# A change to a kernel

A Trainium2 kernel in raw Bass. Each change is traced through the code before it is run; then its result is given, and at the end why.

## The inputs

From the reference program:

~~~python
kernel_name = 'mk_flamingo_gated_d1_seqx_r8_65a035'
~~~

The reference program's inputs, by name, type and shape:

~~~text
x: float32 [4, 512, 128]
ctx_1024: float32 [4, 77, 128]
g_xattn: float32 [1]
g_ffn: float32 [1]
L0_xattn_Wq: float32 [128, 128]
L0_xattn_Wkv: float32 [256, 128]
L0_xattn_Wout: float32 [128, 128]
L0_xattn_bout: float32 [128]
L0_ffn_Wg: float32 [128, 8]
L0_ffn_W1: float32 [8, 128, 512]
L0_ffn_b1: float32 [8, 512]
L0_ffn_W2: float32 [8, 512, 128]
L0_ffn_b2: float32 [8, 128]
~~~

## The kernel

This version passes the check below. Parts that the changes do not touch are left out, as marked.

~~~python
from contextlib import ExitStack
import numpy as np
import concourse.bass as bass
from concourse import mybir
P = 128
B, S, D = 4, 512, 128
KEYS, HEADS, HD = 77, 16, 8
T = S // P
TILES = B * T
GRP = 4
GROUPS = HEADS // GRP
QD = GRP * HD
UNITS = HEADS // (2 * GRP)
HK = HEADS * KEYS
CH = -(-HK // P)
CROWS = [min(P, HK - P * c) for c in range(CH)]
H0 = [P * c // KEYS for c in range(CH)]
CHEADS = 3
VW = HD + 1
NMIN = 64
PTG = [range(0, 4), range(4, 8), range(8, CH)]
E, F, KF = 8, 512, 4
TOK = B * S
REG = TOK + P
PADROW = E * REG
ROWW = D + 1
NOWHERE = 1 << 20
NT = (2 * TOK + E * (P - 1)) // P
U = 3
# ... lines 30 to 35 left out
CW = _o
def constants():
# ... lines 38 to 48 left out
    put("ebase", np.tile(REG * np.arange(E), (P, 1)))
    put("expert", np.tile(np.arange(E), (P, 1)))
    put("le", np.tile((np.arange(E)[None, :] <= np.arange(E)[:, None]).reshape(-1), (P, 1)))
    put("tile", np.tile(np.repeat(np.arange(NT), E), (P, 1)))
    put("tile128", np.tile(P * np.arange(NT), (P, 1)))
# ... lines 54 to 56 left out
def flamingo(nc, x, ctx, g_x, g_f, wq, wkv, wout, bout, wg, w1, b1, w2, b2, cf, ci, out):
    f32, f32r, bf16, i32 = mybir.dt.float32, mybir.dt.float32r, mybir.dt.bfloat16, mybir.dt.int32
    ALU, ACT, AX = mybir.AluOpType, mybir.ActivationFunctionType, mybir.AxisListType.X
    ds = bass.ds
    PE, DVE = mybir.EngineType.PE, mybir.EngineType.DVE
    st = ExitStack()
    with st:
        sb = lambda n, s, d=f32: st.enter_context(nc.sbuf_tensor(n, s, d))
        pb = lambda n, s, d=f32: st.enter_context(nc.psum_tensor(n, s, d))
        sem = lambda n: st.enter_context(nc.semaphore(n))
        rows_dram = nc.dram_tensor("rows_by_expert", [PADROW + P, ROWW], f32, kind="Internal").ap()
        q_dram = nc.dram_tensor("q_parts_dram", [B, 2, P, S], f32, kind="Internal").ap()
        y_dram = nc.dram_tensor("expert_results", [2 * TOK, D], f32, kind="Internal").ap()
        cst = sb("cst", [P, CW])
        cint = sb("cint", [P, 2 * TILES + ROWW], i32)
        C = lambda n: cst[:, CC[n][0]:CC[n][1]]
        ident = C("ident")
# ... lines 74 to 78 left out
        tg = sb("tg", [P, 2])
        bo = sb("bo", [P, D])
        tbo = sb("tbo", [P, D])
        w1_sb = sb("w1_sb", [P, E * F])
        w2_sb = sb("w2_sb", [P, KF, E * D])
        b1_bc = sb("b1_bc", [P, E * F])
        b2_bc = sb("b2_bc", [P, E * D])
        x_sb = sb("x_sb", [P, TILES, D])
        xb = sb("xb", [P, TILES, D])
        x1 = sb("x1", [P, TILES, D])
        ctx_sb = sb("ctx_sb", [KEYS, B, D])
        ctxT = sb("ctxT", [P, 3 * KEYS])
        wk_rep = sb("wk_rep", [P, GROUPS, 4, QD])
        k_high = sb("k_high", [P, GROUPS * KEYS], f32r)
        k_rows = sb("k_rows", [P, GROUPS * KEYS], f32r)
# ... lines 94 to 102 left out
        xn = sb("xn", [P, T, D])
# ... lines 104 to 106 left out
        prob = sb("prob", [P, 2, HK])
# ... lines 108 to 133 left out
        cmp = sb("cmp", [P, 3, NT * E])
        tj = sb("tj", [P, 4, NT])
        first_row = sb("first_row", [P, NT], i32)
        offs = sb("offs", [P, 2, NT + 1], i32)
        xg = sb("xg", [P, U, ROWW])
        xgT = sb("xgT", [P, U, P])
        h1 = prob[:].rearrange("p a n -> p (a n)")[:, 0:U * F].rearrange("p (u f) -> p u f", u=U)
        hT = dif[:].rearrange("p a n -> p (a n)")[:, 0:U * F].rearrange("p (u f) -> p u f", u=U)
        yt = sb("yt", [P, U, D])
        dest = sb("dest", [P, U], i32)
        yy = kblk[:].bitcast(f32).rearrange("p b n -> p (b n)")[:, 0:TILES * 2 * D].rearrange("p (b t d) -> p b t d", b=B, t=T)
        acc, res = xb, x_sb
        sc_ps = pb("sc_ps", [P, 4, 512])
        pt_ps = pb("pt_ps", [P, 2, 512])
        o_ps = pb("o_ps", [P, 512])
        m_ps = pb("m_ps", [P, 512])
        up_ps, ht_ps = sc_ps[:, 0, :], sc_ps[:, 1, :]
        xt_ps, y_ps = pt_ps[:, 0, 0:P], pt_ps[:, 1, 0:D]
        ld_id, ld_c, ld_w, ld_g, ld_wg, ld_e = (sem(n) for n in ("ld_id", "ld_c", "ld_w", "ld_g", "ld_wg", "ld_e"))
        wout_done = sem("wout_done")
        counts_done = sem("counts_done")
        ld_x = [sem(f"ld_x{b}") for b in range(B)]
        ld_ctx = sem("ld_ctx")
# ... lines 157 to 168 left out
        m_full = sem("m_full")
# ... lines 170 to 184 left out
        tab_done = sem("tab_done")
        padded = sem("padded")
        x_tile = [sem(f"x_tile{u}") for u in range(U)]
        y_out = [sem(f"y_out{u}") for u in range(U)]
        xt_full, xt_read = sem("xt_full"), sem("xt_read")
        up_full, h_done = sem("up_full"), sem("h_done")
        ht_full, ht_read = sem("ht_full"), sem("ht_read")
        dn_full, y_done = sem("dn_full"), sem("y_done")
        exp_w = sem("exp_w")
        wts_done = sem("wts_done")
        ld_y = [sem(f"ld_y{b}") for b in range(B)]
        res_done = sem("res_done")
        stored = sem("stored")
        block = st.enter_context(nc.Block())
        def load_offs(engine, i, c, n):
            _, first = nc.values_load_multi_w_load_instructions(
                offs[0:1, 0, ds(i * U + c, n)], engines=[engine], min_val=0, max_val=(E - 1) * F,
                skip_runtime_bounds_check_because="the table holds offsets of experts alone")
            _, second = nc.values_load_multi_w_load_instructions(
                offs[0:1, 1, ds(i * U + c, n)], engines=[engine], min_val=0, max_val=(E - 1) * D,
                skip_runtime_bounds_check_because="the table holds offsets of experts alone")
            return list(zip(first, second))
        def tile(i, c):
            return i * U + c, c % U, i + c // U
        PREP = ["xn", "q", "ctx", "k", "v"]
        POST = ["attn", "out", "norm2", "xs", "logit", "route", "rank"]
        PLACE = {(0, 0): [("attn", -1)], (0, 1): [("xn", 1), ("norm1", 2)], (0, 2): [("q", 1)],
                 (1, 0): [("ctx", 1)], (1, 1): [("k", 1)], (1, 2): [("out", -1)],
                 (2, 1): [("v", 1), ("norm2", -1)], (2, 2): [("xs", -1)],
                 (3, 0): [("logit", -1)], (3, 1): [("route", -1)], (3, 2): [("rank", -1)]}
        def slot_steps(n, k):
            b, t = divmod(n, T)
            return [(s, b + at) for s, at in PLACE.get((t, k), []) if 0 <= b + at < B]
        order = [("w", 0)] + [(s, 0) for s in PREP]
        for n in range(TILES):
            for k in range(3):
                order += slot_steps(n, k)
        order += [(s, B - 1) for s in POST]
        M = {s: i + 1 for i, s in enumerate(s for s in order + [("count", 0)] if s[0] not in ("norm1", "norm2", "route"))}
        def tail(queue, e):
            row = queue.value_load(tbi[0:1, 2, e:e + 1], min_val=REG * e, max_val=REG * e + TOK)
            queue.dma_start(rows_dram[ds(row, P), :], cint[:, 2 * TILES:].bitcast(f32)).then_inc(padded, 16)
        @block.sync
        def _(sp):
            sp.dma_start(x_sb[:, 0:T, :], x[0].rearrange("(t p) d -> p t d", p=P)).then_inc(ld_x[0], 16)
            sp.dma_start(ident, cf[:, 0:P]).then_inc(ld_id, 16)
            sp.dma_start(cst[:, P:], cf[:, P:]).then_inc(ld_c, 16)
            sp.dma_start(ctx_sb[:], ctx.rearrange("b k d -> k b d")).then_inc(ld_ctx, 16)
            sp.dma_start(wg_sb[:, 0:E], wg).then_inc(ld_wg, 16)
            for b in range(1, B):
                sp.dma_start(x_sb[:, T * b:T * b + T, :], x[b].rearrange("(t p) d -> p t d", p=P)).then_inc(ld_x[b], 16)
            def spread_q(b):
                sp.wait_ge(m_read, M["q", b])
                sp.dma_start(q_dram[b].rearrange("h p s -> p h s"), q_parts[:].bitcast(f32)).then_inc(q_out, 16)
                sp.wait_ge(q_out, 16 * (b + 1))
                if b >= 2:
                    sp.wait_ge(sc_full, UNITS * T * (b - 1))
                for k in range(4):
                    sp.dma_start(q_rows[QD * k:QD * k + QD, b % 2, :, :].bitcast(f32),
                                 q_dram[b, k % 2].rearrange("(g r) s -> r g s", r=QD)).then_inc(q_in[b % 2], 16)
            spread_q(0)
            sp.dma_start(w1_sb[:].rearrange("p (e f) -> p e f", e=E), w1.rearrange("e d f -> d e f")).then_inc(ld_e, 16)
            for k in range(KF):
                sp.dma_start(w2_sb[:, k, :].rearrange("p (e d) -> p e d", e=E),
                             w2[:, k * P:k * P + P, :].rearrange("e f d -> f e d")).then_inc(ld_e, 16)
            sp.dma_start(b1_bc[:], b1.rearrange("e f -> (e f)").rearrange("(o n) -> o n", o=1).to_broadcast([P, E * F])).then_inc(ld_e, 16)
            sp.dma_start(b2_bc[:], b2.rearrange("e f -> (e f)").rearrange("(o n) -> o n", o=1).to_broadcast([P, E * D])).then_inc(ld_e, 16)
            for b in range(1, B):
                spread_q(b)
            pad = cint[:, 2 * TILES:].bitcast(f32)
            sp.wait_ge(ld_c, 32)
            sp.dma_start(rows_dram[PADROW:PADROW + P, :], pad).then_inc(padded, 16)
            sp.wait_ge(counts_done, 1)
            for e in range(0, E, 2):
                tail(sp, e)
            sp.wait_ge(tab_done, 1)
            sp.wait_ge(padded, 16 * (E + 1))
            sp.wait_ge(scat, 16 * 2 * TILES)
            def load(i, c, first):
                j, u, _ = tile(i, c)
                if not first:
                    sp.wait_ge(xt_full, j - U + 1)
                    sp.wait_ge(id_done, j - U + 1)
                row = sp.value_load(first_row[0:1, ds(j, 1)], min_val=0, max_val=PADROW)
                sp.dma_start(xg[:, u, :], rows_dram[ds(row, P), :]).then_inc(x_tile[u], 16)
            for u in range(U):
                load(0, u, True)
            with sp.Fori(0, NT // U - 1) as i:
                for c in range(U, 2 * U):
                    load(i, c, False)
            for u in range(U):
                sp.wait_ge(y_out[u], 16 * (NT // U))
            for b in range(B):
                sp.dma_start(yy[:, b, :, :], y_dram[2 * S * b:2 * S * (b + 1), :]
                             .rearrange("(t p k) d -> p t (k d)", p=P, k=2)).then_inc(ld_y[b], 16)
            for b in range(B):
                sp.wait_ge(res_done, b + 1)
                sp.dma_start(out[b].rearrange("(t p) d -> p t d", p=P), res[:, T * b:T * b + T, :]).then_inc(stored, 16)
            sp.wait_ge(stored, 16 * B)
        @block.tensor
        def _(pe):
            def use(step):
                if M[step] > 1:
                    pe.wait_ge(m_read, M[step] - 1)
            def misc(name, b):
                if name in ("norm1", "norm2", "route"):
                    return
                if name == "rank":
                    pe.wait_ge(cast_done, b + 1)
                    use((name, b))
                    r = m_ps[:, 0:T * E]
                    pe.matmul(r, upper_b[:], ohb[:].rearrange("p t e -> p (t e)"), start=True, stop=False, skip_group_check=True)
                    for k in range(1, T):
                        pe.matmul(r[:, k * E:], ones_b[:], ohb[:, 0:T - k, :].rearrange("p t e -> p (t e)"),
                                  start=False, stop=False, skip_group_check=True)
                    for k in range(T):
                        mm = pe.matmul(r[:, k * E:k * E + E], ones_b[:], carryb[:], start=False, stop=k == T - 1, skip_group_check=True)
                    mm.then_inc(m_full, 1)
                    return
                use((name, b))
                if name == "ctx":
                    if b == 0:
                        pe.wait_ge(ld_ctx, 16)
                    mm = pe.transpose(m_ps[:, 0:KEYS], ctx_sb[:, b, :], ident[0:KEYS, 0:KEYS])
                elif name == "k":
                    for g in range(GROUPS):
                        mm = pe.matmul(m_ps[:, g * KEYS:g * KEYS + KEYS], wk_rep[:, g, :, :].rearrange("p a b -> p (a b)"),
                                       ctxT[:, 0:KEYS], start=True, stop=True, skip_group_check=True)
                elif name == "v":
                    if b == 0:
                        pe.wait_ge(set_p, 3)
                    for c in range(CH):
                        o = P * c % KEYS
                        mm = pe.matmul(m_ps[0:P, c * CHEADS * HD:c * CHEADS * HD + NMIN], ctxT[:, o:o + P],
                                       wvT[:, H0[c] * HD:H0[c] * HD + NMIN], start=True, stop=True, skip_group_check=True)
                elif name in ("xn", "attn", "xs"):
                    if name == "attn":
                        pe.wait_ge(o_read, T * (b + 1))
                    else:
                        pe.wait_ge(xn_done if name == "xn" else xs_done, b + 1)
                    src = {"xn": xn, "attn": attn, "xs": xs}[name]
                    for t in range(T):
                        mm = pe.transpose(m_ps[:, t * P:t * P + P], src[:, t, :], ident)
                elif name == "q":
                    mm = pe.matmul(m_ps[:], wT[:, 0:D], xnT[:], start=True, stop=True)
                elif name == "out":
                    if b == 0:
                        pe.wait_ge(wout_done, 1)
                    for t in range(T):
                        mm = pe.matmul(m_ps[:, t * P:t * P + P], attnT[:, t * P:t * P + P], wT[:, D:], start=True, stop=True, skip_group_check=True)
                elif name == "logit":
                    if b == 0:
                        pe.wait_ge(ld_wg, 16)
                    for t in range(T):
                        mm = pe.matmul(m_ps[:, t * NMIN:t * NMIN + NMIN], xsT[:, t * P:t * P + P], wg_sb[:], start=True, stop=True, skip_group_check=True)
                mm.then_inc(m_full, 1)
            def scores(n):
                b, t = divmod(n, T)
                if t == 0:
                    pe.wait_ge(q_in[b % 2], 16 * 4 * (b // 2 + 1))
                    pe.wait_ge(k_done, b + 1)
                for u in range(UNITS):
                    i = n * UNITS + u
                    if i >= 2:
                        pe.wait_ge(sc_read, i - 1)
                    for g in range(2):
                        h = (2 * u + g) * GRP * KEYS
                        mm = pe.matmul(sc_ps[:, 2 * (i % 2) + g, 0:GRP * KEYS], q_rows[:, b % 2, 2 * u + g, t * P:t * P + P],
                                       kblk[:, b, h:h + GRP * KEYS], start=True, stop=True)
                    mm.then_inc(sc_full, 1)
            def turn_probs(n):
                pe.wait_ge(pr_done, n + 1)
                for g, cs in enumerate(PTG):
                    i = n * len(PTG) + g
                    if i >= 2:
                        pe.wait_ge(pt_read, i - 1)
                    for k, c in enumerate(cs):
                        mm = pe.transpose(pt_ps[0:CROWS[c], i % 2, k * P:k * P + P], prob[:, n % 2, c * P:c * P + CROWS[c]], ident)
                    mm.then_inc(pt_full, 1)
            def values(n):
                b, t = divmod(n, T)
# ... lines 366 to 369 left out
                for g, cs in enumerate(PTG):
                    pe.wait_ge(pt_read, n * len(PTG) + g + 1)
                    for c in cs:
                        mm = pe.matmul(o_ps[:, H0[c] * VW:H0[c] * VW + NMIN], pT[0:CROWS[c], n % 2, c * P:c * P + P],
                                       vblk[0:CROWS[c], b, c, :],
                                       start=c == 0, stop=c == CH - 1, skip_group_check=True)
                mm.then_inc(pv_done, 1)
            pe.wait_ge(ld_id, 16)
            pe.wait_ge(ld_w, 48)
            for k in range(4):
                mm = pe.transpose(m_ps[:, k * D:k * D + D], w_in[:, k, :], ident)
            mm.then_inc(m_full, 1)
            for name in PREP:
                misc(name, 0)
            scores(0)
            def slot_of(n, k):
                for step in slot_steps(n, k):
                    misc(*step)
# ... lines 388 to 398 left out
            pe.wait_ge(cast_done, B + 1)
            pe.matmul(m_ps[:, 0:E], ones_b[:], carryb[:], start=True, stop=True).then_inc(m_full, 1)
            def x_turn(i, c):
                j, u, w = tile(i, c)
                pe.wait_ge(x_tile[u], 16 * (w + 1))
                if c:
                    pe.wait_ge(xt_read, j)
                pe.transpose(xt_ps, xg[:, u, 0:D], ident).then_inc(xt_full, 1)
            def up(i, c, ex):
                j, u, w = tile(i, c)
                pe.wait_ge(xt_read, j + 1)
                if c:
                    pe.wait_ge(h_done, j)
                pe.matmul(up_ps, xgT[:, u, :], w1_sb[:, ds(ex, F)], start=True, stop=True).then_inc(up_full, 1)
            def h_turn(i, c):
                j, u, w = tile(i, c)
                pe.wait_ge(h_done, j + 1)
                for k in range(KF):
                    mm = pe.transpose(ht_ps[:, k * P:k * P + P], h1[:, u, k * P:k * P + P], ident)
                mm.then_inc(ht_full, 1)
            def down(i, c, ex):
                j, u, w = tile(i, c)
                pe.wait_ge(ht_read, j + 1)
                if c:
                    pe.wait_ge(y_done, j)
                for k in range(KF):
                    mm = pe.matmul(y_ps, hT[:, u, k * P:k * P + P], w2_sb[:, k, ds(ex, D)], start=k == 0, stop=k == KF - 1)
                mm.then_inc(dn_full, 1)
            def step(i, c, at, turn=True):
                now, before = at
                h_turn(i, c - 1)
                if turn:
                    x_turn(i, c + 1)
                up(i, c, now)
                down(i, c - 1, before)
            pe.wait_ge(tab_done, 1)
            pe.wait_ge(ld_e, 16 * (3 + KF))
            x_turn(0, 0)
            x_turn(0, 1)
            at = load_offs(PE, 0, 0, 2)
            up(0, 0, at[0][0])
            step(0, 1, at[1])
            with pe.Fori(0, NT // U - 1) as i:
                at = load_offs(PE, i, 2, U)
                for c in range(2, 2 + U):
                    step(i, c, at[c - 2])
            i = NT // U - 1
            at = load_offs(PE, i, 2, 2)
            step(i, 2, at[0], turn=False)
            h_turn(i, 2)
            down(i, 2, at[1][1])
        @block.scalar
        def _(act):
            act.dma_start(w_in[:, 0, :], wq).then_inc(ld_w, 16)
            act.dma_start(w_in[:, 1:3, :], wkv.rearrange("(k o) i -> o k i", k=2)).then_inc(ld_w, 16)
            act.dma_start(w_in[:, 3, :], wout).then_inc(ld_w, 16)
            act.dma_start(cint[:], ci).then_inc(ld_c, 16)
            act.dma_start(gates[:, 0:1], g_x.rearrange("(o n) -> o n", o=1).to_broadcast([P, 1])).then_inc(ld_g, 16)
            act.dma_start(gates[:, 1:2], g_f.rearrange("(o n) -> o n", o=1).to_broadcast([P, 1])).then_inc(ld_g, 16)
            act.dma_start(bo[:], bout.rearrange("(o n) -> o n", o=1).to_broadcast([P, D])).then_inc(ld_g, 16)
            act.wait_ge(ld_g, 48)
            act.activation(tg[:], gates[:], ACT.Tanh).then_inc(tanh_done, 1)
            def misc(name, b):
                if name not in ("k", "q", "xn", "attn", "xs", "logit"):
                    return
                act.wait_ge(m_full, M[name, b])
                if name == "k":
                    if b:
                        act.wait_ge(m_read, M["k", b - 1])
                    act.activation(k_high[:], m_ps[:, 0:GROUPS * KEYS], ACT.Copy).then_inc(k_hi, 1)
                elif name == "q":
                    if b:
                        act.wait_ge(q_out, 16 * b)
                    act.activation(q_parts[:, 0, :], m_ps[:], ACT.Copy).then_inc(q_high, 1)
                elif name == "logit":
                    if b:
                        act.wait_ge(slots_done, b)
                    act.activation(lg[:], m_ps[:, 0:T * NMIN].rearrange("p (t n) -> p t n", n=NMIN)[:, :, 0:E], ACT.Copy).then_inc(m_read, 1)
                else:
                    dst = {"xn": xnT, "attn": attnT, "xs": xsT}[name]
                    act.activation(dst[:], m_ps[:], ACT.Copy).then_inc(m_read, 1)
            def exps(n):
                act.wait_ge(sc_read, UNITS * (n + 1))
                if n >= 2:
                    act.wait_ge(pt_full, len(PTG) * (n - 1))
                act.activation(prob[:, n % 2, :], dif[:, n % 2, :], ACT.Exp).then_inc(pr_done, 1)
# ... lines 485 to 501 left out
            def slot_of(n, k):
                for step in slot_steps(n, k):
                    misc(*step)
# ... lines 505 to 516 left out
            act.activation(wts[:, 0, :], gap[:], ACT.Exp).then_inc(exp_w, 1)
            def x_copy(i, c):
                j, u, w = tile(i, c)
                act.wait_ge(xt_full, j + 1)
                if c >= U:
                    act.wait_ge(up_full, j - U + 1)
                act.activation(xgT[:, u, :], xt_ps, ACT.Copy).then_inc(xt_read, 1)
            def relu(i, c):
                j, u, w = tile(i, c)
                act.wait_ge(ht_full, j + 1)
                if c >= U:
                    act.wait_ge(dn_full, j - U + 1)
                act.activation(hT[:, u, :], ht_ps, ACT.Relu).then_inc(ht_read, 1)
            def step(i, c):
                relu(i, c - 1)
                x_copy(i, c + 1)
            x_copy(0, 0)
            x_copy(0, 1)
            for c in range(1, U + 1):
                step(0, c)
            with act.Fori(0, NT // U - 2) as i:
                for c in range(U + 1, 2 * U + 1):
                    step(i, c)
            step(NT // U - 2, U + 1)
            relu(NT // U - 2, U + 1)
            relu(NT // U - 2, U + 2)
        @block.vector
        def _(dve):
            n_d = [0]
            def do(ins):
                n_d[0] += 1
                ins.then_inc(d, 1)
                dve.wait_ge(d, n_d[0])
            def read_m(ins):
                ins.then_inc(m_read, 1)
            def stats(src, stat, mv, half, rs, seeded):
                for t in range(T):
                    last = dve.bn_stats(stat[:, t, :], src[:, t, :])
                do(last)
                for t in range(T):
                    last = dve.bn_aggr(mv[:, t, :], stat[:, t, :])
                do(last)
                v, a = guess[:, 0, :], guess[:, 1, :]
                dve.tensor_scalar(half, mv[:, :, 1], 1e-5, -0.5, ALU.add, ALU.mult)
                do(dve.tensor_scalar(v, mv[:, :, 1], 1e-5, None, ALU.add))
                do(dve.tensor_single_scalar(a.bitcast(i32), v.bitcast(i32), 1, ALU.logical_shift_right))
                dve.tensor_scalar(rs.bitcast(i32), a.bitcast(i32), -1.0, float(0x5F3759DF), ALU.mult, ALU.add).then_inc(seeded, 1)
            def normalised(dst, src, mv, rs, signal):
                for t in range(T):
                    last = dve.tensor_scalar(dst[:, t, :], src[:, t, :], mv[:, t, 0:1], rs[:, t:t + 1], ALU.subtract, ALU.mult)
                last.then_inc(signal, 1)
            def bt(a, b):
                return a[:, T * b:T * b + T]
            def stats1(b):
                dve.wait_ge(ld_x[b], 16)
                if b:
                    dve.wait_ge(seed1, b)
                stats(bt(x_sb, b), stat1, bt(mv1, b), bt(half1, b), bt(rs1, b), seed1)
            def misc(name, b):
                if name == "ctx":
                    dve.wait_ge(m_full, M[name, b])
                    for k in range(3):
                        last = dve.tensor_copy(ctxT[:, k * KEYS:k * KEYS + KEYS], m_ps[:, 0:KEYS])
                    read_m(last)
                elif name == "norm1":
                    dve.wait_ge(root1, b + 1)
                    if b:
                        dve.wait_ge(m_full, M["xn", b - 1])
                    normalised(xn, bt(x_sb, b), bt(mv1, b), bt(rs1, b), xn_done)
                elif name == "k":
# ... lines 587 to 589 left out
                    dve.scalar_tensor_tensor(k_rows[:], k_high[:].bitcast(f32), C("klow"), m_ps[:, 0:GROUPS * KEYS],
                                             ALU.mult, ALU.add).then_inc(m_read, 1)
                elif name == "q":
                    dve.wait_ge(q_high, b + 1)
                    dve.tensor_tensor(q_parts[:, 1, :], m_ps[:], q_parts[:, 0, :].bitcast(f32), ALU.subtract).then_inc(m_read, 1)
                elif name == "v":
                    dve.wait_ge(m_full, M[name, b])
                    v = vblk[:, b, :, 0:CHEADS * VW].rearrange("p c (h w) -> p c h w", w=VW)
                    read_m(dve.tensor_tensor(v[:, :, :, 0:HD], m_ps[:, 0:CH * CHEADS * HD].rearrange("p (c h w) -> p c h w", h=CHEADS, w=HD),
                                             C("vmask").rearrange("p (c h) -> p c h", c=CH).unsqueeze(3).to_broadcast([P, CH, CHEADS, HD]), ALU.mult))
                elif name == "out":
                    dve.wait_ge(m_full, M[name, b])
                    dve.wait_ge(xb_done, b + 1)
                    dve.tensor_tensor(x1[:, T * b:T * b + T, :].rearrange("p t d -> p (t d)"), m_ps[:],
                                      xb[:, T * b:T * b + T, :].rearrange("p t d -> p (t d)"), ALU.add).then_inc(m_read, 1)
                    dve.wait_ge(m_read, M[name, b])
                    if b:
# ... lines 607 to 647 left out
            def softmax(n):
                for u in range(UNITS):
                    i = n * UNITS + u
                    dve.wait_ge(sc_full, i + 1)
                    s = sc_ps[:, 2 * (i % 2):2 * (i % 2) + 2, 0:GRP * KEYS].rearrange("p g (h k) -> p g h k", k=KEYS)
                    m = smax[:, u, 0:2 * GRP].rearrange("p (g h) -> p g h", g=2)
                    do(dve.tensor_reduce(m, s, AX, ALU.max))
                    if u == 0 and n >= 2:
                        dve.wait_ge(pr_done, n - 1)
                    o = dif[:, n % 2, u * 2 * GRP * KEYS:(u + 1) * 2 * GRP * KEYS].rearrange("p (g h k) -> p g h k", g=2, k=KEYS)
                    dve.tensor_tensor(o, s, m.unsqueeze(3).to_broadcast([P, 2, GRP, KEYS]), ALU.subtract).then_inc(sc_read, 1)
            def normalise(n):
                b, t = divmod(n, T)
                dve.wait_ge(pv_done, n + 1)
                if t == 0 and b:
                    dve.wait_ge(m_full, M["attn", b - 1])
                ov = o_ps[:, 0:HEADS * VW].rearrange("p (h w) -> p h w", w=VW)
                do(dve.reciprocal(rsum[:], ov[:, :, HD]))
                dve.tensor_tensor(attn[:, t, :].rearrange("p (h w) -> p h w", w=HD), ov[:, :, 0:HD],
                                  rsum[:].unsqueeze(2).to_broadcast([P, HEADS, HD]), ALU.mult).then_inc(o_read, 1)
            do(dve.memset(carry[:], 0.0))
            do(dve.memset(offs[:], 0))
            stats1(0)
            dve.wait_ge(m_full, 1)
            dve.tensor_scalar(wT[:, 0:D], m_ps[:, 0:D], float(HD) ** -0.5, None, ALU.mult)
            dve.tensor_copy(wk_rep[:], m_ps[:, D:2 * D].rearrange("p (g r) -> p g r", g=GROUPS).unsqueeze(2).to_broadcast([P, GROUPS, 4, QD]))
            dve.tensor_copy(wvT[:, 0:D], m_ps[:, 2 * D:3 * D])
            read_m(dve.tensor_copy(wT[:, D:], m_ps[:, 3 * D:]))
            misc("norm1", 0)
            stats1(1)
            misc("q", 0)
            misc("ctx", 0)
            dve.wait_ge(ld_c, 32)
            misc("k", 0)
            dve.wait_ge(set_p, 3)
# ... lines 683 to 693 left out
            def slot_of(n, k):
                for step in slot_steps(n, k):
                    misc(*step)
# ... lines 697 to 705 left out
            dve.tensor_copy(carryb[:], carry[:]).then_inc(cast_done, 1)
            dve.wait_ge(m_full, M["count", 0])
            cnt = m_ps[:, 0:E]
            dve.tensor_tensor(tbi[:, 2, :], cnt, C("ebase"), ALU.add).then_inc(counts_done, 1)
            do(dve.tensor_scalar(tbi[:, 0, :], cnt, float(P - 1), None, ALU.add))
            do(dve.tensor_single_scalar(tbi[:, 1, :], tbi[:, 0, :], 7, ALU.logical_shift_right))
# ... lines 712 to 721 left out
            do(dve.scalar_tensor_tensor(tj[:, 2, :], tj[:, 1, :], -float(P), C("tile128"), ALU.mult, ALU.add))
            do(dve.scalar_tensor_tensor(tj[:, 3, :], tj[:, 0, :], float(REG), tj[:, 2, :], ALU.mult, ALU.add))
            dve.tensor_scalar(first_row[:], tj[:, 3, :], float(PADROW), None, ALU.min)
            dve.tensor_scalar(offs[:, 0, 0:NT], tj[:, 0, :], float(E - 1), float(F), ALU.min, ALU.mult)
            dve.tensor_scalar(offs[:, 1, 1:NT + 1], tj[:, 0, :], float(E - 1), float(D), ALU.min, ALU.mult).then_inc(tab_done, 1)
            dve.wait_ge(exp_w, 1)
            do(dve.tensor_scalar(wts[:, 1, :], wts[:, 0, :], 1.0, None, ALU.add))
            do(dve.reciprocal(wts[:, 1, :], wts[:, 1, :]))
            do(dve.tensor_scalar(wts[:, 2, :], wts[:, 1, :], tg[:, 1:2], None, ALU.mult))
            dve.tensor_tensor(wts[:, 3, :], wts[:, 0, :], wts[:, 2, :], ALU.mult).then_inc(wts_done, 1)
            dve.wait_ge(tab_done, 1)
            dve.wait_ge(ld_e, 16 * (3 + KF))
            def hidden(i, c, ex):
                j, u, w = tile(i, c)
                dve.wait_ge(up_full, j + 1)
                if c >= U:
                    dve.wait_ge(ht_full, j - U + 1)
                dve.tensor_tensor(h1[:, u, :], up_ps, b1_bc[:, ds(ex, F)], ALU.add).then_inc(h_done, 1)
            def result(i, c, ex):
                j, u, w = tile(i, c)
                dve.wait_ge(dn_full, j + 1)
                if c >= U:
                    dve.wait_ge(y_out[u], 16 * w)
                dve.tensor_tensor(yt[:, u, :], y_ps, b2_bc[:, ds(ex, D)], ALU.add).then_inc(y_done, 1)
            def step(i, c, at):
                hidden(i, c, at[0])
                result(i, c - 1, at[1])
            at = load_offs(DVE, 0, 0, U + 1)
            hidden(0, 0, at[0][0])
            for c in range(1, U + 1):
                step(0, c, at[c])
            with dve.Fori(0, NT // U - 2) as i:
                at = load_offs(DVE, i, U + 1, U)
                for c in range(U + 1, 2 * U + 1):
                    step(i, c, at[c - U - 1])
            i = NT // U - 2
            at = load_offs(DVE, i, U + 1, 3)
            step(i, U + 1, at[0])
            step(i, U + 2, at[1])
            result(i, U + 2, at[2][1])
            for b in range(B):
                dve.wait_ge(ld_y[b], 16)
                for t in range(T):
# ... lines 765 to 767 left out
                for t in range(T):
                    n = T * b + t
                    last = dve.scalar_tensor_tensor(res[:, n, :], yy[:, b, t, D:2 * D], wts[:, 3, n:n + 1], acc[:, n, :], ALU.mult, ALU.add)
                last.then_inc(res_done, 1)
        @block.gpsimd
        def _(pool):
# ... lines 774 to 777 left out
            def done(ins):
                steps[0] += 1
                ins.then_inc(p_step, 1)
                pool.wait_ge(p_step, steps[0])
            def k_block(b):
                pool.wait_ge(m_read, M["k", b])
                pool.tensor_tensor(kblk[:, b, :].rearrange("p (g h k) -> p g h k", g=GROUPS, k=KEYS),
                                   k_rows[:].bitcast(f32).rearrange("p (g k) -> p g k", g=GROUPS).unsqueeze(2).to_broadcast([P, GROUPS, GRP, KEYS]),
                                   C("kmask").unsqueeze(1).unsqueeze(3).to_broadcast([P, GROUPS, GRP, KEYS]), ALU.mult).then_inc(k_done, 1)
            def newton_root(b, seeded, half, rs, rooted):
                pool.wait_ge(seeded, b + 1)
                h, y = half[:, T * b:T * b + T], rs[:, T * b:T * b + T]
                for k in range(3):
                    done(pool.tensor_tensor(newton[:], y, y, ALU.mult))
                    done(pool.tensor_tensor(newton[:], newton[:], h, ALU.mult))
                    done(pool.tensor_scalar(newton[:], newton[:], 1.5, None, ALU.add))
                    last = pool.tensor_tensor(y, y, newton[:], ALU.mult)
                    if k < 2:
                        done(last)
                last.then_inc(rooted, 1)
                pool.wait_ge(rooted, b + 1)
            def with_bias(b):
                pool.wait_ge(ld_x[b], 16)
                pool.tensor_tensor(xb[:, T * b:T * b + T, :], x_sb[:, T * b:T * b + T, :],
                                   tbo[:].unsqueeze(1).to_broadcast([P, T, D]), ALU.add).then_inc(xb_done, 1)
# ... lines 803 to 837 left out
            def ids(i, c):
                j, u, w = tile(i, c)
                pool.wait_ge(x_tile[u], 16 * (w + 1))
                if c >= U:
                    pool.wait_ge(y_out[u], 16 * w)
                at = xg[:, u, D:ROWW].bitcast(i32)
                pool.tensor_tensor(dest[:, u:u + 1], at, cint[:, 2 * TILES:2 * TILES + 1], ALU.add).then_inc(id_done, 1)
            def y_send(i, c):
                j, u, w = tile(i, c)
                n = j + 1 if isinstance(i, int) else pool.snap(j + 1)
                pool.wait_ge(id_done, n)
                pool.wait_ge(y_done, n)
                pool.reg_add(bound, last, 1)
                pool.indirect_dma_start(out=y_dram, out_offset=bass.IndirectOffsetOnAxis(ap=dest[:, u:u + 1], axis=0),
                                        in_=yt[:, u, :], in_offset=None, bounds_check=bound, oob_is_err=False).then_inc(y_out[u], 16)
# ... lines 853 to 863 left out
_INS = ["x", "ctx_1024", "g_xattn", "g_ffn", "L0_xattn_Wq", "L0_xattn_Wkv", "L0_xattn_Wout", "L0_xattn_bout",
        "L0_ffn_Wg", "L0_ffn_W1", "L0_ffn_b1", "L0_ffn_W2", "L0_ffn_b2"]
_OUTS = [((B, S, D), "float32")]
def kernel(**inputs):
# ... lines 868 to 874 left out
    for name, a in given + list(zip(("constants", "integers"), constants())):
        arrays[f"in_{name}_dram"] = a
        args.append(nc.dram_tensor(f"in_{name}_dram", a.shape, _mybir.dt.from_np(a.dtype), kind="ExternalInput").ap())
    for i, (shape, dtype) in enumerate(_OUTS):
        dt = _mybir.dt.from_np(_np.dtype(dtype))
        args.append(nc.dram_tensor(f"out_{i}_dram", shape, dt, kind="ExternalOutput").ap())
# ... lines 881 to 884 left out
~~~

## The check

Each version is built for the chip and then run in the instruction-level simulator with its race detector on. The run must end, and the outputs must be finite and agree with the reference within bounds. A version can fail by a data race, a semaphore race, a deadlock, NaN or inf, wrong values, a read of memory that it has not written, or a refusal by the build. The simulator fills memory that was never written with NaN and refuses most reads of bytes that still belong to an earlier tile.

## Change 1, to the kernel above

~~~diff
--- before.py
+++ after.py
@@ -79,15 +79,16 @@
         tg = sb("tg", [P, 2])
         bo = sb("bo", [P, D])
         tbo = sb("tbo", [P, D])
-        w1_sb = sb("w1_sb", [P, E * F])
-        w2_sb = sb("w2_sb", [P, KF, E * D])
-        b1_bc = sb("b1_bc", [P, E * F])
-        b2_bc = sb("b2_bc", [P, E * D])
+        w1_sb = sb("w1_sb", [P, E, F + KF])
+        w1_now = sb("w1_now", [P, U, F + KF])
+        b1_in = sb("b1_in", [E * KF, P])
+        w2_sb = sb("w2_sb", [P, E, KF, D])
+        b2_bc = sb("b2_bc", [P, E, D])
         x_sb = sb("x_sb", [P, TILES, D])
         xb = sb("xb", [P, TILES, D])
         x1 = sb("x1", [P, TILES, D])
         ctx_sb = sb("ctx_sb", [KEYS, B, D])
-        ctxT = sb("ctxT", [P, 3 * KEYS])
+        ctxT = sb("ctxT", [P, B, 3, KEYS])
         wk_rep = sb("wk_rep", [P, GROUPS, 4, QD])
         k_high = sb("k_high", [P, GROUPS * KEYS], f32r)
         k_rows = sb("k_rows", [P, GROUPS * KEYS], f32r)
@@ -134,10 +135,9 @@
         cmp = sb("cmp", [P, 3, NT * E])
         tj = sb("tj", [P, 4, NT])
         first_row = sb("first_row", [P, NT], i32)
-        offs = sb("offs", [P, 2, NT + 1], i32)
+        tile_expert = sb("tile_expert", [P, NT], i32)
         xg = sb("xg", [P, U, ROWW])
         xgT = sb("xgT", [P, U, P])
-        h1 = prob[:].rearrange("p a n -> p (a n)")[:, 0:U * F].rearrange("p (u f) -> p u f", u=U)
         hT = dif[:].rearrange("p a n -> p (a n)")[:, 0:U * F].rearrange("p (u f) -> p u f", u=U)
         yt = sb("yt", [P, U, D])
         dest = sb("dest", [P, U], i32)
@@ -147,9 +147,11 @@
         pt_ps = pb("pt_ps", [P, 2, 512])
         o_ps = pb("o_ps", [P, 512])
         m_ps = pb("m_ps", [P, 512])
-        up_ps, ht_ps = sc_ps[:, 0, :], sc_ps[:, 1, :]
+        up_ps = sc_ps[:, 0:U, :]
         xt_ps, y_ps = pt_ps[:, 0, 0:P], pt_ps[:, 1, 0:D]
         ld_id, ld_c, ld_w, ld_g, ld_wg, ld_e = (sem(n) for n in ("ld_id", "ld_c", "ld_w", "ld_g", "ld_wg", "ld_e"))
+        ld_b1 = sem("ld_b1")
+        w1_ready = sem("w1_ready")
         wout_done = sem("wout_done")
         counts_done = sem("counts_done")
         ld_x = [sem(f"ld_x{b}") for b in range(B)]
@@ -188,7 +190,6 @@
         y_out = [sem(f"y_out{u}") for u in range(U)]
         xt_full, xt_read = sem("xt_full"), sem("xt_read")
         up_full, h_done = sem("up_full"), sem("h_done")
-        ht_full, ht_read = sem("ht_full"), sem("ht_read")
         dn_full, y_done = sem("dn_full"), sem("y_done")
         exp_w = sem("exp_w")
         wts_done = sem("wts_done")
@@ -196,26 +197,23 @@
         res_done = sem("res_done")
         stored = sem("stored")
         block = st.enter_context(nc.Block())
-        def load_offs(engine, i, c, n):
-            _, first = nc.values_load_multi_w_load_instructions(
-                offs[0:1, 0, ds(i * U + c, n)], engines=[engine], min_val=0, max_val=(E - 1) * F,
-                skip_runtime_bounds_check_because="the table holds offsets of experts alone")
-            _, second = nc.values_load_multi_w_load_instructions(
-                offs[0:1, 1, ds(i * U + c, n)], engines=[engine], min_val=0, max_val=(E - 1) * D,
-                skip_runtime_bounds_check_because="the table holds offsets of experts alone")
-            return list(zip(first, second))
+        def load_experts(engine, i, c, n):
+            _, v = nc.values_load_multi_w_load_instructions(
+                tile_expert[0:1, ds(i * U + c, n)], engines=[engine], min_val=0, max_val=E - 1,
+                skip_runtime_bounds_check_because="the table holds experts alone")
+            return v
         def tile(i, c):
             return i * U + c, c % U, i + c // U
-        PREP = ["xn", "q", "ctx", "k", "v"]
+        PREP = ["xn", "q", "k", "v"]
         POST = ["attn", "out", "norm2", "xs", "logit", "route", "rank"]
         PLACE = {(0, 0): [("attn", -1)], (0, 1): [("xn", 1), ("norm1", 2)], (0, 2): [("q", 1)],
-                 (1, 0): [("ctx", 1)], (1, 1): [("k", 1)], (1, 2): [("out", -1)],
+                 (1, 1): [("k", 1)], (1, 2): [("out", -1)],
                  (2, 1): [("v", 1), ("norm2", -1)], (2, 2): [("xs", -1)],
                  (3, 0): [("logit", -1)], (3, 1): [("route", -1)], (3, 2): [("rank", -1)]}
         def slot_steps(n, k):
             b, t = divmod(n, T)
             return [(s, b + at) for s, at in PLACE.get((t, k), []) if 0 <= b + at < B]
-        order = [("w", 0)] + [(s, 0) for s in PREP]
+        order = [("w", 0), ("ctx", 0), ("b1", 0)] + [(s, 0) for s in PREP]
         for n in range(TILES):
             for k in range(3):
                 order += slot_steps(n, k)
@@ -231,6 +229,7 @@
             sp.dma_start(cst[:, P:], cf[:, P:]).then_inc(ld_c, 16)
             sp.dma_start(ctx_sb[:], ctx.rearrange("b k d -> k b d")).then_inc(ld_ctx, 16)
             sp.dma_start(wg_sb[:, 0:E], wg).then_inc(ld_wg, 16)
+            sp.dma_start(b1_in[:], b1.rearrange("e (k p) -> (e k) p", k=KF)).then_inc(ld_b1, 16)
             for b in range(1, B):
                 sp.dma_start(x_sb[:, T * b:T * b + T, :], x[b].rearrange("(t p) d -> p t d", p=P)).then_inc(ld_x[b], 16)
             def spread_q(b):
@@ -243,12 +242,10 @@
                     sp.dma_start(q_rows[QD * k:QD * k + QD, b % 2, :, :].bitcast(f32),
                                  q_dram[b, k % 2].rearrange("(g r) s -> r g s", r=QD)).then_inc(q_in[b % 2], 16)
             spread_q(0)
-            sp.dma_start(w1_sb[:].rearrange("p (e f) -> p e f", e=E), w1.rearrange("e d f -> d e f")).then_inc(ld_e, 16)
+            sp.dma_start(w1_sb[:, :, 0:F], w1.rearrange("e d f -> d e f")).then_inc(ld_e, 16)
             for k in range(KF):
-                sp.dma_start(w2_sb[:, k, :].rearrange("p (e d) -> p e d", e=E),
-                             w2[:, k * P:k * P + P, :].rearrange("e f d -> f e d")).then_inc(ld_e, 16)
-            sp.dma_start(b1_bc[:], b1.rearrange("e f -> (e f)").rearrange("(o n) -> o n", o=1).to_broadcast([P, E * F])).then_inc(ld_e, 16)
-            sp.dma_start(b2_bc[:], b2.rearrange("e f -> (e f)").rearrange("(o n) -> o n", o=1).to_broadcast([P, E * D])).then_inc(ld_e, 16)
+                sp.dma_start(w2_sb[:, :, k, :], w2[:, k * P:k * P + P, :].rearrange("e f d -> f e d")).then_inc(ld_e, 16)
+            sp.dma_start(b2_bc[:].rearrange("p e d -> p (e d)"), b2.rearrange("e f -> (e f)").rearrange("(o n) -> o n", o=1).to_broadcast([P, E * D])).then_inc(ld_e, 16)
             for b in range(1, B):
                 spread_q(b)
             pad = cint[:, 2 * TILES:].bitcast(f32)
@@ -303,19 +300,22 @@
                     return
                 use((name, b))
                 if name == "ctx":
-                    if b == 0:
-                        pe.wait_ge(ld_ctx, 16)
-                    mm = pe.transpose(m_ps[:, 0:KEYS], ctx_sb[:, b, :], ident[0:KEYS, 0:KEYS])
+                    pe.wait_ge(ld_ctx, 16)
+                    for k in range(B):
+                        mm = pe.transpose(m_ps[:, k * KEYS:k * KEYS + KEYS], ctx_sb[:, k, :], ident[0:KEYS, 0:KEYS])
+                elif name == "b1":
+                    pe.wait_ge(ld_b1, 16)
+                    mm = pe.transpose(m_ps[:, 0:E * KF], b1_in[:], ident[0:E * KF, 0:E * KF])
                 elif name == "k":
                     for g in range(GROUPS):
                         mm = pe.matmul(m_ps[:, g * KEYS:g * KEYS + KEYS], wk_rep[:, g, :, :].rearrange("p a b -> p (a b)"),
-                                       ctxT[:, 0:KEYS], start=True, stop=True, skip_group_check=True)
+                                       ctxT[:, b, 0, :], start=True, stop=True, skip_group_check=True)
                 elif name == "v":
                     if b == 0:
                         pe.wait_ge(set_p, 3)
                     for c in range(CH):
                         o = P * c % KEYS
-                        mm = pe.matmul(m_ps[0:P, c * CHEADS * HD:c * CHEADS * HD + NMIN], ctxT[:, o:o + P],
+                        mm = pe.matmul(m_ps[0:P, c * CHEADS * HD:c * CHEADS * HD + NMIN], ctxT[:, b, :, :].rearrange("p r k -> p (r k)")[:, o:o + P],
                                        wvT[:, H0[c] * HD:H0[c] * HD + NMIN], start=True, stop=True, skip_group_check=True)
                 elif name in ("xn", "attn", "xs"):
                     if name == "attn":
@@ -379,7 +379,7 @@
             for k in range(4):
                 mm = pe.transpose(m_ps[:, k * D:k * D + D], w_in[:, k, :], ident)
             mm.then_inc(m_full, 1)
-            for name in PREP:
+            for name in ["ctx", "b1"] + PREP:
                 misc(name, 0)
             scores(0)
             def slot_of(n, k):
@@ -404,49 +404,44 @@
                 if c:
                     pe.wait_ge(xt_read, j)
                 pe.transpose(xt_ps, xg[:, u, 0:D], ident).then_inc(xt_full, 1)
-            def up(i, c, ex):
+            def up(i, c):
                 j, u, w = tile(i, c)
                 pe.wait_ge(xt_read, j + 1)
-                if c:
-                    pe.wait_ge(h_done, j)
-                pe.matmul(up_ps, xgT[:, u, :], w1_sb[:, ds(ex, F)], start=True, stop=True).then_inc(up_full, 1)
-            def h_turn(i, c):
+                pe.wait_ge(w1_ready, j + 1)
+                if c >= U:
+                    pe.wait_ge(h_done, j - U + 1)
+                for k in range(KF):
+                    mm = pe.matmul(up_ps[:, u, k * P:k * P + P], w1_now[:, u, k * P:k * P + P], xgT[:, u, :],
+                                   start=True, stop=True, skip_group_check=True)
+                mm.then_inc(up_full, 1)
+            def down(i, c, ex):
                 j, u, w = tile(i, c)
                 pe.wait_ge(h_done, j + 1)
-                for k in range(KF):
-                    mm = pe.transpose(ht_ps[:, k * P:k * P + P], h1[:, u, k * P:k * P + P], ident)
-                mm.then_inc(ht_full, 1)
-            def down(i, c, ex):
-                j, u, w = tile(i, c)
-                pe.wait_ge(ht_read, j + 1)
                 if c:
                     pe.wait_ge(y_done, j)
                 for k in range(KF):
-                    mm = pe.matmul(y_ps, hT[:, u, k * P:k * P + P], w2_sb[:, k, ds(ex, D)], start=k == 0, stop=k == KF - 1)
+                    mm = pe.matmul(y_ps, hT[:, u, k * P:k * P + P], w2_sb[:, ds(ex, 1), k, :], start=k == 0, stop=k == KF - 1)
                 mm.then_inc(dn_full, 1)
-            def step(i, c, at, turn=True):
-                now, before = at
-                h_turn(i, c - 1)
+            def step(i, c, ex, turn=True):
                 if turn:
                     x_turn(i, c + 1)
-                up(i, c, now)
-                down(i, c - 1, before)
+                up(i, c)
+                down(i, c - 1, ex)
             pe.wait_ge(tab_done, 1)
-            pe.wait_ge(ld_e, 16 * (3 + KF))
+            pe.wait_ge(ld_e, 16 * (2 + KF))
             x_turn(0, 0)
             x_turn(0, 1)
-            at = load_offs(PE, 0, 0, 2)
-            up(0, 0, at[0][0])
-            step(0, 1, at[1])
+            up(0, 0)
+            ex = load_experts(PE, 0, 0, 1)
+            step(0, 1, ex[0])
             with pe.Fori(0, NT // U - 1) as i:
-                at = load_offs(PE, i, 2, U)
+                ex = load_experts(PE, i, 1, U)
                 for c in range(2, 2 + U):
-                    step(i, c, at[c - 2])
+                    step(i, c, ex[c - 2])
             i = NT // U - 1
-            at = load_offs(PE, i, 2, 2)
-            step(i, 2, at[0], turn=False)
-            h_turn(i, 2)
-            down(i, 2, at[1][1])
+            ex = load_experts(PE, i, 1, 2)
+            step(i, 2, ex[0], turn=False)
+            down(i, 2, ex[1])
         @block.scalar
         def _(act):
             act.dma_start(w_in[:, 0, :], wq).then_inc(ld_w, 16)
@@ -523,23 +518,26 @@
                 act.activation(xgT[:, u, :], xt_ps, ACT.Copy).then_inc(xt_read, 1)
             def relu(i, c):
                 j, u, w = tile(i, c)
-                act.wait_ge(ht_full, j + 1)
+                act.wait_ge(up_full, j + 1)
                 if c >= U:
                     act.wait_ge(dn_full, j - U + 1)
-                act.activation(hT[:, u, :], ht_ps, ACT.Relu).then_inc(ht_read, 1)
+                for k in range(KF):
+                    a = act.activation(hT[:, u, k * P:k * P + P], up_ps[:, u, k * P:k * P + P], ACT.Relu,
+                                       bias=w1_now[:, u, F + k:F + k + 1])
+                a.then_inc(h_done, 1)
             def step(i, c):
-                relu(i, c - 1)
                 x_copy(i, c + 1)
+                relu(i, c)
             x_copy(0, 0)
-            x_copy(0, 1)
-            for c in range(1, U + 1):
+            for c in range(U):
                 step(0, c)
             with act.Fori(0, NT // U - 2) as i:
-                for c in range(U + 1, 2 * U + 1):
+                for c in range(U, 2 * U):
                     step(i, c)
-            step(NT // U - 2, U + 1)
-            relu(NT // U - 2, U + 1)
-            relu(NT // U - 2, U + 2)
+            i = NT // U - 2
+            step(i, U)
+            step(i, U + 1)
+            relu(i, U + 2)
         @block.vector
         def _(dve):
             n_d = [0]
@@ -576,7 +574,7 @@
                 if name == "ctx":
                     dve.wait_ge(m_full, M[name, b])
                     for k in range(3):
-                        last = dve.tensor_copy(ctxT[:, k * KEYS:k * KEYS + KEYS], m_ps[:, 0:KEYS])
+                        last = dve.tensor_copy(ctxT[:, :, k, :], m_ps[:, 0:B * KEYS].rearrange("p (b k) -> p b k", k=KEYS))
                     read_m(last)
                 elif name == "norm1":
                     dve.wait_ge(root1, b + 1)
@@ -666,17 +664,18 @@
                 dve.tensor_tensor(attn[:, t, :].rearrange("p (h w) -> p h w", w=HD), ov[:, :, 0:HD],
                                   rsum[:].unsqueeze(2).to_broadcast([P, HEADS, HD]), ALU.mult).then_inc(o_read, 1)
             do(dve.memset(carry[:], 0.0))
-            do(dve.memset(offs[:], 0))
             stats1(0)
             dve.wait_ge(m_full, 1)
             dve.tensor_scalar(wT[:, 0:D], m_ps[:, 0:D], float(HD) ** -0.5, None, ALU.mult)
             dve.tensor_copy(wk_rep[:], m_ps[:, D:2 * D].rearrange("p (g r) -> p g r", g=GROUPS).unsqueeze(2).to_broadcast([P, GROUPS, 4, QD]))
             dve.tensor_copy(wvT[:, 0:D], m_ps[:, 2 * D:3 * D])
             read_m(dve.tensor_copy(wT[:, D:], m_ps[:, 3 * D:]))
+            misc("ctx", 0)
+            dve.wait_ge(m_full, M["b1", 0])
+            read_m(dve.tensor_copy(w1_sb[:, :, F:], m_ps[:, 0:E * KF].rearrange("p (e k) -> p e k", k=KF)))
             misc("norm1", 0)
             stats1(1)
             misc("q", 0)
-            misc("ctx", 0)
             dve.wait_ge(ld_c, 32)
             misc("k", 0)
             dve.wait_ge(set_p, 3)
@@ -722,43 +721,42 @@
             do(dve.scalar_tensor_tensor(tj[:, 2, :], tj[:, 1, :], -float(P), C("tile128"), ALU.mult, ALU.add))
             do(dve.scalar_tensor_tensor(tj[:, 3, :], tj[:, 0, :], float(REG), tj[:, 2, :], ALU.mult, ALU.add))
             dve.tensor_scalar(first_row[:], tj[:, 3, :], float(PADROW), None, ALU.min)
-            dve.tensor_scalar(offs[:, 0, 0:NT], tj[:, 0, :], float(E - 1), float(F), ALU.min, ALU.mult)
-            dve.tensor_scalar(offs[:, 1, 1:NT + 1], tj[:, 0, :], float(E - 1), float(D), ALU.min, ALU.mult).then_inc(tab_done, 1)
+            dve.tensor_scalar(tile_expert[:], tj[:, 0, :], float(E - 1), None, ALU.min).then_inc(tab_done, 1)
             dve.wait_ge(exp_w, 1)
             do(dve.tensor_scalar(wts[:, 1, :], wts[:, 0, :], 1.0, None, ALU.add))
             do(dve.reciprocal(wts[:, 1, :], wts[:, 1, :]))
             do(dve.tensor_scalar(wts[:, 2, :], wts[:, 1, :], tg[:, 1:2], None, ALU.mult))
             dve.tensor_tensor(wts[:, 3, :], wts[:, 0, :], wts[:, 2, :], ALU.mult).then_inc(wts_done, 1)
             dve.wait_ge(tab_done, 1)
-            dve.wait_ge(ld_e, 16 * (3 + KF))
-            def hidden(i, c, ex):
+            dve.wait_ge(ld_e, 16 * (2 + KF))
+            def weights(i, c, ex):
                 j, u, w = tile(i, c)
-                dve.wait_ge(up_full, j + 1)
                 if c >= U:
-                    dve.wait_ge(ht_full, j - U + 1)
-                dve.tensor_tensor(h1[:, u, :], up_ps, b1_bc[:, ds(ex, F)], ALU.add).then_inc(h_done, 1)
+                    dve.wait_ge(h_done, j - U + 1)
+                dve.tensor_copy(w1_now[:, u:u + 1, :], w1_sb[:, ds(ex, 1), :]).then_inc(w1_ready, 1)
             def result(i, c, ex):
                 j, u, w = tile(i, c)
                 dve.wait_ge(dn_full, j + 1)
                 if c >= U:
                     dve.wait_ge(y_out[u], 16 * w)
-                dve.tensor_tensor(yt[:, u, :], y_ps, b2_bc[:, ds(ex, D)], ALU.add).then_inc(y_done, 1)
-            def step(i, c, at):
-                hidden(i, c, at[0])
-                result(i, c - 1, at[1])
-            at = load_offs(DVE, 0, 0, U + 1)
-            hidden(0, 0, at[0][0])
-            for c in range(1, U + 1):
-                step(0, c, at[c])
+                dve.tensor_tensor(yt[:, u, :].unsqueeze(1), y_ps.unsqueeze(1), b2_bc[:, ds(ex, 1), :], ALU.add).then_inc(y_done, 1)
+            def step(i, c, ex, ahead):
+                weights(i, c + 2, ahead)
+                result(i, c, ex)
+            ex = load_experts(DVE, 0, 0, U + 2)
+            weights(0, 0, ex[0])
+            weights(0, 1, ex[1])
+            for c in range(U):
+                step(0, c, ex[c], ex[c + 2])
             with dve.Fori(0, NT // U - 2) as i:
-                at = load_offs(DVE, i, U + 1, U)
-                for c in range(U + 1, 2 * U + 1):
-                    step(i, c, at[c - U - 1])
+                ex = load_experts(DVE, i, U, U + 2)
+                for c in range(U, 2 * U):
+                    step(i, c, ex[c - U], ex[c - U + 2])
             i = NT // U - 2
-            at = load_offs(DVE, i, U + 1, 3)
-            step(i, U + 1, at[0])
-            step(i, U + 2, at[1])
-            result(i, U + 2, at[2][1])
+            ex = load_experts(DVE, i, U, 3)
+            step(i, U, ex[0], ex[2])
+            result(i, U + 1, ex[1])
+            result(i, U + 2, ex[2])
             for b in range(B):
                 dve.wait_ge(ld_y[b], 16)
                 for t in range(T):
~~~

### Trace

1. Hunks in order.
 - Buffers: `w1_sb` becomes [P,8,516]. `w1_now` [P,3,516] and `b1_in` [32,128] are new. `w2_sb` becomes [P,E,KF,D], `b2_bc` [P,E,D] and `ctxT` [P,B,3,77]. `b1_bc` and `h1` go, and `tile_expert` replaces `offs`.
 - PSUM: `up_ps` takes banks 0..2 of `sc_ps`; `ht_ps` goes.
 - Semaphores: `ld_b1` and `w1_ready` are new; `ht_full` and `ht_read` go. `h_done` moves to ScalarE.
 - Order: one `ctx` step for all batches, then a `b1` step, both ahead of `xn`.
 - DMA: `b1` goes to `b1_in`, and `ld_e` gets 6 increments of 16.
 - PE, ACT, DVE: the expert loop computes the hidden layer transposed, with weights copied ahead and bias added in the Relu.

2. Space. `w1_sb` grows by 128 bytes a partition, `w1_now` adds 6192, `b1_in` 512, `ctxT` 2772. `b1_bc` frees 16384. The sum shrinks.

3. M numbering. `order` starts w=1, ctx=2, b1=3, xn=4, q=5, k=6, v=7. PE issues w, then `["ctx", "b1"] + PREP`, the same sequence. DVE issues `read_m` for w, then ctx after `m_full` 2, then b1 after `m_full` 3. ACT takes xn at 4. Can an increment of `m_read` come out of turn? PE step s waits `m_read` s-1 before it raises `m_full` to s, so the increments form a single chain.

4. Does the early placement deadlock? PE ctx needs `ld_ctx` and b1 needs `ld_b1`, both plain sync DMAs queued before the first `spread_q`. PE xn waits `xn_done`, which DVE gives in `norm1` after b1. For `ctx` and `b1` DVE needs only `m_full` 2 and 3 before that. No cycle.

5. ctx contents. The four transposes fill columns 0..307 of the `m_ps` bank, each [128,77] from 77 partitions with `ident[0:KEYS, 0:KEYS]`. The copy reads [P,4,77] and writes `ctxT[:, :, k, :]`, also [P,4,77], for k=0..2. The v slice starts at o at most 76 and ends at or below 204, under 231. PE reads of `ctxT` follow `m_read`. No later step rewrites it, so dropping ctx at slot (1,0) removes a hazard as well as a producer. Any use of `M["ctx", b]` for b above 0 in the left-out lines cannot be judged.

6. b1 contents. Row e*4+k of `b1_in` holds b1[e, 128k..]; the transpose gives column e*4+k by p. The copy puts it at `w1_sb[:, e, F+k]`. The w1 DMA writes only columns 0:F, so the bytes are disjoint. DVE's later read of its own write comes after later waits such as `dve.wait_ge(m_read, M[name, b])` in "out". This closes the same-engine read-after-write that the Trainium skill (VectorE) warns of.

7. `ld_e`. w1 once, w2 four times, b2 once: 6 DMAs, 96. Both waits ask `16 * (2 + KF)` = 96. All landed.

8. Table. `tile_expert` = min(tj, 7) as int32, with `tab_done` on that instruction. PE and DVE wait `tab_done` before loading. NT=(4096+1016)//128=39. The widest dynamic load is DVE at i=10: 33..37. PE at i=11 reads 34..36. In range, with nothing read unwritten, so the removed `memset(offs)` leaves nothing uncovered; `n_d` counts itself.

9. PE trips.
 - Prologue: x_turn 0,1; up 0; step(0,1): x_turn 2, up 1, down 0 with ex[0]=expert 0.
 - i=0: x_turn 3,4,5; up 2,3,4; down 1,2,3 with entries 1,2,3.
 - i=5: up 17,18,19; down 16,17,18 with entries 16..18.
 - i=11: x_turn to 38, up to 37, down to 36.
 - Tail i=12: up 38, down 37 (entry 37), down 38 (entry 38).
 All 39 occur once.

10. ACT trips. x_copy 0; steps 0,1,2 give x_copy 1..3 and relu 0..2. The loop i=0..10 gives relu 3i+3..3i+5, up to 35, and x_copy up to 36. Tail: x_copy 37, relu 36, x_copy 38, relu 37, relu 38. Complete.

11. DVE trips. weights 0,1; steps give weights 2,3,4 and result 0,1,2. Loop i=0: entries 3..7, weights 5,6,7 with ex[2..4], results 3,4,5 with ex[0..2]. i=10: weights 35..37, results 33..35. Tail i=11: weights 38 with ex[2]=entry 38, result 36, then 37, 38. Complete and matched.

12. Bank reuse: `up` guards with `if c >= U`, yet the PE loop begins at c=2. At i=1, c=2 the tile is 5 and its slot 2 still may hold tile 2. Does anything order up(5) after relu(2)? The direct wait is absent. `pe.wait_ge(w1_ready, j + 1)` asks 6, and weights(5) is called with c=5, so it waited `h_done` >= 3, which is relu(2) complete. The same holds for tile 38: `w1_ready` 39 follows `h_done` 36. The weights calls with c=3 and 4 in the prologue wait for 1 and 2. The missing guard is covered transitively.

13. `w1_now` reuse. weights(j) waits `h_done` j-2, so relu(j-3) has read the bias columns. That relu waited `up_full`, so the matmuls have read the weights. ACT's bias read follows DVE's write through `w1_ready`, PE and `up_full`.

14. `hT` and `xgT`. relu(j) waits `dn_full` j-2, so down(j-3) is finished. x_copy(j) waits `up_full` j-2. In ACT's loop relu has c from 3 and x_copy from 4; in the prologue x_copy(0,3) waits 1. down(j) waits `h_done` j+1, raised by the fourth Relu; ScalarE is strict FIFO. `hT` sits on `dif`, whose attention users end before `tab_done`, which PE awaited before `up_full`.

15. Banks: PE writes bank u while ACT reads another; `xt_ps` is guarded by `xt_read`, `y_ps` by `y_done`. Bank 2 was used by scores, whose DVE reads precede `tab_done`. Four `start=True` groups in one bank use disjoint columns and do not accumulate, so clearing the bits does no harm.

16. Loop deadlock. DVE weights(c+2) needs relu(c-1), then result(c) needs down(c), which PE issues after up(c+1). up(c+1) needs `w1_ready` c+2, already given. x_turn(c+2) needs x_copy(c+1), placed before relu(c) on ACT. relu(c) needs up(c) and down(c-3). No cycle.

17. Maths and operands. The stationary `w1_now` is D by 128 hidden units, the moving `xgT` D by tokens, so output is hidden by tokens with a per-partition bias: right for Relu. `down` takes `hT` as stationary, hidden block k against `w2_sb` block k. The moving operand `w2_sb[:, ds(ex, 1), k, :]` is [P,1,128] against `y_ps` [P,128]; 128 elements each. Whether a builder shape check objects cannot be settled here. The DVE operands were given equal ranks by `unsqueeze(1)`, with only one PSUM input.

18. Weighing. No printed line gives a race, a stall or a wrong index. The riskiest new access is the up write into bank 2 at c=2, closed by `pe.wait_ge(w1_ready, j + 1)` together with the `h_done` wait in `weights`. What remains is the rank of the moving operand and the left-out lines. The forecast is a pass.

Verdict before the run: it passes the check (chance of passing: 84 in 100).

### Result

The version passed the check.

## Why change 1 passed

A near version failed with a data race:

~~~text
RaceCondition: Single-core race (core 0)
WRITE(yt) without proper synchronization with prior op READ(yt) that updates y_out1 to 16, but this WRITE only waited on y_out1 >= 0. The prior op is SDMA packets on SWDGE queue 0 (qPoolDynamic) engines 0,1,2,3,4,5,6,7,8,9,10,11,12,13,14,15 (#33 on engine 0).
Prior Instruction I-2962 :  PL DMACopy out=[dt.float32@expert_results_set:[[128, 4096], [1, 128]]] in=[dt.float32@yt_set+128:[[384, 128], [1, 128]], dt.int32@dest_set+1:[[3, 128], [1, 1]], R[Pool_bound]] queue=qPoolDynamic mode=Copy oob_is_err=False cce_op=AluOpType.bypass single_packet=False ant_dge_precooked=False  update:S[y_out1]+=16
[cut]
~~~

From that version to this one:

~~~diff
--- before.py
+++ after.py
@@ -741,17 +741,21 @@
                     dve.wait_ge(y_out[u], 16 * w)
                 dve.tensor_tensor(yt[:, u, :].unsqueeze(1), y_ps.unsqueeze(1), b2_bc[:, ds(ex, 1), :], ALU.add).then_inc(y_done, 1)
-            ex = load_experts(DVE, 0, 0, U)
+            def step(i, c, ex, ahead):
+                weights(i, c + 2, ahead)
+                result(i, c, ex)
+            ex = load_experts(DVE, 0, 0, U + 2)
+            weights(0, 0, ex[0])
+            weights(0, 1, ex[1])
             for c in range(U):
-                weights(0, c, ex[c])
-            result(0, 0, ex[0])
-            with dve.Fori(0, NT // U - 1) as i:
-                ex = load_experts(DVE, i, 1, U + 2)
-                for c in range(U):
-                    weights(i, U + c, ex[U - 1 + c])
-                    result(i, c + 1, ex[c])
-            i = NT // U - 1
-            ex = load_experts(DVE, i, 1, 2)
-            result(i, 1, ex[0])
-            result(i, 2, ex[1])
+                step(0, c, ex[c], ex[c + 2])
+            with dve.Fori(0, NT // U - 2) as i:
+                ex = load_experts(DVE, i, U, U + 2)
+                for c in range(U, 2 * U):
+                    step(i, c, ex[c - U], ex[c - U + 2])
+            i = NT // U - 2
+            ex = load_experts(DVE, i, U, 3)
+            step(i, U, ex[0], ex[2])
+            result(i, U + 1, ex[1])
+            result(i, U + 2, ex[2])
             for b in range(B):
                 dve.wait_ge(ld_y[b], 16)
~~~

The fragile place is reuse of `yt`. `result` waits only under `if c >= U: dve.wait_ge(y_out[u], 16 * w)`, so the wait depends on the `c` passed, not on the tile number. Here the loop is `for c in range(U, 2 * U)`. Every looped result therefore has c = 3, 4 or 5 and w = i + 1. Tile 3i + 4 in slot 1 waits for `y_out[1]` to reach 16(i + 1), one full DMA increment for each earlier use of the slot. The tail calls with `U`, `U + 1` and `U + 2` at i = 11 wait for 192. Only the first three results skip the wait, and their slots are fresh.

The near version called `result(i, c + 1, ex[c])` for c = 0, 1, 2. The calls with 1 and 2 took no `y_out` wait even when i was above 0, and neither did its tail. The message fits: a WRITE of `yt` "only waited on y_out1 >= 0" against the scatter reading `yt_set+128`, which is slot 1. The second access is likely the looped `result(i, c + 1, ex[c])` with c = 0 at i = 1. `y_done` and `dn_full` say nothing about that read being finished. By the Trainium skill on DMA, only the full 16 shows that a DMA is done. The missing wait comes from the code; the race comes from the message.

On a chip. No chip run of this version is shown, and a pass in the simulator leaves that open.

The trace in hindsight. Step 12 did the most: it found a guard missing because the PE loop starts at c=2 and closed it through `pe.wait_ge(w1_ready, j + 1)` and the `h_done` wait in `weights`. Steps 13 and 14 closed `w1_now`, `xgT` and `hT`.

The gap is `yt`. Step 11 recounted the `result` calls but never tested their `y_out[u]` wait, which is where the near version broke, so step 18's riskiest access is another one.

The pass settles step 17's doubt about the rank of `w2_sb[:, ds(ex, 1), k, :]` for this build, and step 5's about `M["ctx", b]` in left-out lines. Step 6 leaned partly on a sample wait.

To carry over. When a software-pipelined loop is re-based and its reuse waits sit under a test such as `if c >= U`, check for every ring, output buffers read by a DMA included, that each looped and tail call passes a `c` that turns the wait on, or name the other wait that covers it.
